# A change to a kernel

A Trainium2 kernel in raw Bass. Each change is traced through the code before it is run; then its result is given, and at the end why.

## The inputs

From the reference program:

~~~python
kernel_name = 'mk_decoder_postln_d1_seqx_r8_305cf8'
~~~

The reference program's inputs, by name, type and shape:

~~~text
x: float32 [2, 512, 128]
ctx_1024: float32 [2, 154, 128]
L0_attn_Wq: float32 [128, 128]
L0_attn_Wk: float32 [128, 128]
L0_attn_Wv: float32 [128, 128]
L0_attn_Wo: float32 [128, 128]
L0_attn_bo: float32 [128]
L0_xattn_Wq: float32 [128, 128]
L0_xattn_bq: float32 [128]
L0_xattn_Wk: float32 [128, 128]
L0_xattn_bk: float32 [128]
L0_xattn_Wv: float32 [128, 128]
L0_xattn_bv: float32 [128]
L0_xattn_Wo: float32 [128, 128]
L0_xattn_bo: float32 [128]
L0_ffn_gate_w: float32 [15, 128]
L0_ffn_fc1_w: float32 [15, 256, 128]
L0_ffn_fc1_b: float32 [15, 256]
L0_ffn_geglu_mult: float32 [15, 128]
L0_ffn_fc2_w: float32 [15, 128, 128]
L0_ffn_fc2_b: float32 [15, 128]
L0_ffn_s_fc1_w: float32 [512, 128]
L0_ffn_s_fc1_b: float32 [512]
L0_ffn_s_geglu_mult: float32 [256]
L0_ffn_s_fc2_w: float32 [128, 256]
L0_ffn_s_fc2_b: float32 [128]
~~~

## The kernel

This version passes the check below. Parts that the changes do not touch are left out, as marked.

~~~python
from contextlib import ExitStack
import concourse.bass as bass
from concourse import mybir
F32 = mybir.dt.float32
F32R = mybir.dt.float32r
BF16 = mybir.dt.bfloat16
ALU = mybir.AluOpType
ACT = mybir.ActivationFunctionType
AX = mybir.AxisListType
P = 128
D = 128
B, N = 2, 512
NT = B * N // P
TPB = N // P
H, DH = 16, 8
NS = 154
C2 = NS - P
QA = N - NS
QB0 = QA - 2 * P
QB = P - QB0
G = 4
E = 15
U = 17
LNEPS = 1e-5
EPS = 1e-6
NEG = -1e10
PAD = -3e38
SCALE = DH ** -0.5
UPL = 4
R = 4
WSPLIT = P
HK = [0,3,6,1,2,3,6,2,3,6]
XA, XB, XC, XD, XE, XF, XG, XH, XI = 5, 8, 1, 14, 0, 5, 8, 9, 1
LAG = 3
assert QB == C2 and QB0 + QB == P and U == 1 + UPL * 4
def build(nc, x, xT, ctxT, wA, boA, wqs, wks, bqs, bks, wv, bv, wo, wop, boX, gateT, w1T, b1, mult,
          w2T, b2, comb_dram, out):
    with ExitStack() as ctx:
        def sb(name, shape, dt=F32):
            return ctx.enter_context(nc.sbuf_tensor(name, shape, dt))
        def sem(name):
            return ctx.enter_context(nc.semaphore(name))
        bank = [ctx.enter_context(nc.psum_tensor(f"bank{i}", [P, 512], F32)) for i in range(8)]
        ident = sb("ident", [P, P])
        ident16 = sb("ident16", [P, P], BF16)
        identr = sb("identr", [P, P], F32R)
        headmask = sb("headmask", [P, P])
        selD = sb("selD", [P, P])
        maskf = sb("maskf", [P, 2, P])
        maskS = sb("maskS", [P, P], BF16)
        maskT = sb("maskT", [P, P], BF16)
        lomask = sb("lomask", [P, 2])
        mcol = sb("mcol", [P, 1])
        x_sb = sb("x_sb", [P, NT, D])
        xT_sb = sb("xT_sb", [P, NT * P])
        wA_sb = sb("wA_sb", [P, 4 * D])
        ctx_sb = sb("ctx_sb", [P, B * NS])
        bo_bc = sb("bo_bc", [P, 3, D])
        wqs_sb = sb("wqs_sb", [P, G, P])
        wks_sb = sb("wks_sb", [P, G, P])
        bqk_sb = sb("bqk_sb", [P, 2, G])
        wv_sb = sb("wv_sb", [P, D])
        wo_sb = sb("wo_sb", [P, D])
        wop_sb = sb("wop_sb", [P, G, D])
        gate_sb = sb("gate_sb", [P, 16])
        w1_sb = sb("w1_sb", [P, U, 2 * P])
        b1_sb = sb("b1_sb", [P, U, 2])
        mult_sb = sb("mult_sb", [P, U])
        w2_sb = sb("w2_sb", [P, U, D])
        b2_sb = sb("b2_sb", [16, D])
        ek = sb("ek", [P, 4, 2, P])
        ksb = sb("ksb", [P, NT, P])
        vsb = sb("vsb", [P, NT, P + 1])
        eq = sb("eq", [P, B, N])
        qT = sb("qT", [P, B, N])
        bd = sb("bd", [P, B, P + H])
        rden = sb("rden", [P, 4, 2, H])
        osb = sb("osb", [P, 4, 2, P])
        oT = sb("oT", [P, 2, 4, P])
        xb = sb("xb", [P, NT, D])
        y = sb("y", [P, NT, D])
        st = sb("st", [P, NT, 6])
        mv = sb("mv", [P, NT, 2])
        lnv = sb("lnv", [P, NT])
        rstd = sb("rstd", [P, NT])
        x1 = sb("x1", [P, NT, D])
        x1b = osb[:].rearrange("p i t d -> p (i t) d")
        epsc = sb("epsc", [P, 1])
        vx = sb("vx", [P, B, 2, D])
        va = sb("va", [P, B, 2, H, 32])
        mvT = sb("mvT", [P, B])
        mv_bc = sb("mv_bc", [P, B, P])
        mv_t2 = sb("mv_t2", [P, B, P])
        cb = sb("cb", [P, B, D])
        fullk = sb("fullk", [P, G, B * NS])
        fullq = fullk
        stacks = sb("stacks", [P, 2, G, B * NS], F32R)
        hisk = sb("hisk", [P, G, B * NS], F32R)
        hisq = hisk
        ks = stacks[:, 0, :, :]
        qs = stacks[:, 1, :, :]
        x1T = sb("x1T", [P, B, NS])
        mA = sb("mA", [P, B, H])
        mB = sb("mB", [P, B, H])
        mmA = sb("mmA", [P, G, P])
        mmB = sb("mmB", [P, G, P])
        pT1 = sb("pT1", [P, B, H, NS])
        pT2 = sb("pT2", [P, B, H, C2])
        oraw = sb("oraw", [P, B, G, NS])
        rdx = fullk[:].rearrange("p g (b n) -> p (g b n)", b=B).rearrange("p (b g n) -> p b g n", b=B, g=G)
        on = sb("on", [P, B, G, 2 * P])
        st2 = sb("st2", [P, NT, 6])
        mv2 = sb("mv2", [P, NT, 2])
        lnv2 = sb("lnv2", [P, NT])
        rstd2 = sb("rstd2", [P, NT])
        y2 = x_sb
        x2 = xb
        x2hi = sb("x2hi", [P, B, N], F32R)
        x2lo = sb("x2lo", [P, B, N], F32R)
        ghi = sb("ghi", [P, 16], F32R)
        glo = sb("glo", [P, 16], F32R)
        LG = E + 5
        lg = sb("lg", [P, NT, LG])
# ... lines 124 to 164 left out
        S = {n: sem(n) for n in names}
        slot_filled = [[sem(f"slot_filled{s}{j}") for j in range(UPL)] for s in range(B)]
        block = ctx.enter_context(nc.Block())
        PAIRS = [(2, 3), (6, 7), (0, 1), (4, 5)]
        POS = {t: 2 * i + j for i, pr in enumerate(PAIRS) for j, t in enumerate(pr)}
        NUMBANK = [4, 5, 0, 1]
        KSTBANK = [7, 2, 3, 6]
        WOBANK = [6, 7]
        ORDER2 = [0, 1, 4, 5, 2, 3, 6, 7]
        HALF = [ORDER2[0:4], ORDER2[4:8]]
        X2BANK = [7, 7]
        WOXBANK = [1, 5]
        OUTBANK = [4, 5]
        WALK = [(0, 7, False), (7, 15, True), (15, 22, False), (22, 30, True), (30, 2 * U, False)]
        def walk(engine, item, after={}):
            for n0, n1, loop in WALK:
                if not loop:
                    for n in range(n0, n1):
                        item(n, n // U, n % U, n)
                        for step in after.get(n, ()):
                            step()
                else:
                    with engine.Fori(0, (n1 - n0) // UPL) as i:
                        for j in range(UPL):
                            item(UPL * i + (n0 + j), n0 // U, UPL * i + (n0 + j - U * (n0 // U)), n0 + j)
        def hooks(*steps):
            after = {}
            for n, step in steps:
                after.setdefault(n, []).append(step)
            return after
        def PE_AFTER(wo_x, attended_x2, router, comb_transposes, y_transposes):
            return hooks((HK[0], lambda: wo_x(1)), (HK[1], attended_x2), (HK[2], lambda: router(1)),
                         (15, lambda: comb_transposes(1)), (20, lambda: y_transposes(0)))
        def back(n, s, u, k):
            if isinstance(n, int):
                return n - k, (n - k) // U, (n - k) % U
            return n - k, s, u - k
        def slot(k):
            return k // G, k % G
# ... lines 204 to 243 left out
        def _(pe):
# ... lines 245 to 263 left out
            def kstack(g):
                mm(bank[KSTBANK[g]][:, 0:B * NS], wks_sb[:, g, :], ctx_sb[:], start=True, stop=True).then_inc(S["kst_mm"], 1)
# ... lines 266 to 277 left out
            def num(i):
                b = PAIRS[i][0] // TPB
                pe.wait_ge(S["q_ready"], b + 1)
                pe.wait_ge(S["bdk_ready"], b + 1)
                if i == 2:
                    pe.wait_ge(S["bdk_ready"], B)
                if i < 2:
                    pe.wait_ge(S["q_ready"], i + 1)
                for j, t in enumerate(PAIRS[i]):
                    r = mm(bank[NUMBANK[i]][:, j * 256:j * 256 + P + H], qT[:, b, (t % TPB) * P:(t % TPB + 1) * P],
                           bd[:, b, :], start=True, stop=True)
                r.then_inc(S["num_mm"], 1)
            def o_transposes(i):
                pe.wait_ge(S["o_ready"], i + 1)
                if i == 0:
                    pe.wait_ge(S["c_ident"], 1)
                    pe.wait_ge(S["kst_full"], 2)
                if i == 2:
                    pe.wait_ge(S["kst_full"], 3)
                for j in range(2):
                    c = (i % 2) * 2 + j
                    r = nc.tensor.transpose(bank[2 + i // 2][:, c * P:(c + 1) * P], osb[:, i, j, :], ident[:])
                if i % 2:
                    r.then_inc(S["oT_mm"], 1)
            def wo_a(h):
                pe.wait_ge(S["oT_ready"], h + 1)
                if h == 0:
                    pe.wait_ge(S["kst_full"], 4)
                else:
                    pe.wait_ge(S["cb_ready"], 1)
                for c in range(4):
                    r = mm(bank[WOBANK[h]][:, c * P:(c + 1) * P], oT[:, h, c, :], wA_sb[:, 3 * D:4 * D], start=True, stop=True)
                r.then_inc(S["wo_mm"], 1)
# ... lines 311 to 316 left out
            for b in range(B):
                mm(bank[7][:, b:b + 1], vx[:, b, 0, :], mcol[:], start=True, stop=False)
                i = mm(bank[7][:, b:b + 1], vx[0:C2, b, 1, :], mcol[0:C2, :], start=False, stop=True)
            i.then_inc(S["mean_mm"], 1)
            o_transposes(1)
# ... lines 322 to 348 left out
            def scores(n):
# ... lines 350 to 354 left out
                for j in range(2):
                    v, g = slot(2 * c + j)
                    rows = slice(32 * v, 32 * v + 32)
                    mm(bk[:, j * NS:(j + 1) * NS], qs[rows, g, q0 + QB:q0 + NS], ks[rows, g, q0:q0 + NS],
                       start=(j == 0), stop=False, skip_group_check=True, tile_position=(32 * v, 0))
                for j in range(2):
                    v, g = slot(2 * c + j)
                    rows = slice(32 * v, 32 * v + 32)
                    b0 = 2 * NS + j * C2
                    mm(bk[0:QB, b0:b0 + C2], qs[rows, g, q0:q0 + QB], ks[rows, g, q0:q0 + C2],
                       start=False, stop=False, skip_group_check=True, tile_position=(32 * v, 0))
                mm(bk[0:QB, 2 * NS:2 * NS + 2 * C2].rearrange("p (h n) -> p h n", h=2), ident16[0:QB, 0:QB],
                   maskS[0:QB, 0:C2].unsqueeze(1).broadcast_to([QB, 2, C2]), start=False, stop=False, skip_group_check=True)
                mm(bk[:, 0:2 * NS].rearrange("p (h n) -> p h n", h=2)[:, :, C2:NS], ident16[:],
                   maskS[:].unsqueeze(1).broadcast_to([P, 2, P]), start=False, stop=True, skip_group_check=True)\
                    .then_inc(S["s_mm"], 1)
            def max_transposes(b):
                pe.wait_ge(S["mlo_ready"], 2 * (b + 1))
                if b:
                    pe.wait_ge(S["lg_ready"], 1)
                    pe.wait_ge(S["x2lo_ready"], 1)
                for g in range(G):
                    o = bank[6 + g // 2][:, (g % 2) * NS:(g % 2 + 1) * NS]
                    nc.tensor.transpose(o[:, 0:QB], mmB[0:QB, g, :], ident[0:QB, 0:QB])
                    r = nc.tensor.transpose(o[:, QB:NS], mmA[:, g, :], ident[:])
                r.then_inc(S["mt_mm"], 1)
            def scores_T(n):
# ... lines 382 to 387 left out
                for j in range(2):
                    v, g = slot(2 * c + j)
                    rows = slice(32 * v, 32 * v + 32)
                    mm(bk[:, j * NS:(j + 1) * NS], ks[rows, g, q0:q0 + P], qs[rows, g, q0:q0 + NS],
                       start=(j == 0), stop=False, skip_group_check=True, tile_position=(32 * v, 0))
                for j in range(2):
                    v, g = slot(2 * c + j)
                    rows = slice(32 * v, 32 * v + 32)
                    b0 = 2 * NS + j * C2
                    mm(bk[0:C2, b0:b0 + C2], ks[rows, g, q0 + P:q0 + NS], qs[rows, g, q0 + P:q0 + NS],
                       start=False, stop=False, skip_group_check=True, tile_position=(32 * v, 0))
                mm(bk[0:C2, 2 * NS:2 * NS + 2 * C2].rearrange("p (h n) -> p h n", h=2), ident16[0:C2, 0:C2],
                   maskT[0:C2, 0:C2].unsqueeze(1).broadcast_to([C2, 2, C2]), start=False, stop=False, skip_group_check=True)
                mm(bk[:, 0:2 * NS].rearrange("p (h n) -> p h n", h=2)[:, :, 0:P], ident16[:],
                   maskT[:].unsqueeze(1).broadcast_to([P, 2, P]), start=False, stop=True, skip_group_check=True)\
                    .then_inc(S["sT_mm"], 1)
            def pv(b, u):
                pe.wait_ge(S["p_ready"], 2 * (8 * b + 2 * u + 2))
                pe.wait_ge(S["va_ready"], 1 + 2 * B)
                if b == 1 and u == 0:
                    pe.wait_ge(S["oraw_ready"], 2)
                o = bank[4 + u // 2][:, (u % 2) * NS:(u % 2 + 1) * NS]
                for w in range(G):
                    k = G * u + w
                    mm(o[32 * w:32 * w + 32, :], va[:, b, 0, k, :], pT1[:, b, k, :], start=(u % 2 == 0), stop=False,
                       skip_group_check=True, tile_position=(0, 32 * w))
                for w in range(G):
                    k = G * u + w
                    r = mm(o[32 * w:32 * w + 32, P:NS], va[0:C2, b, 1, k, :], pT2[0:C2, b, k, :], start=False, stop=True,
                           skip_group_check=True, tile_position=(0, 32 * w))
                r.then_inc(S["pv_mm"], 1)
            def den_bc(b):
                pe.wait_ge(S["c_selD"], 1)
                for hf in range(2):
                    pe.wait_ge(S["oraw_ready"], 2 * b + hf + 1)
                    pe.wait_ge(S["cT_ready"], 1)
                    if b:
                        pe.wait_ge(S["rln_ready"], 2)
                    mm(bank[6 + hf][:, 0:2 * NS], selD[:], oraw[:, b, 2 * hf:2 * hf + 2, :].rearrange("p u n -> p (u n)"),
                       start=True, stop=True).then_inc(S["db_mm"], 1)
            def wo_x(b):
                pe.wait_ge(S["on_ready"], 2 * (b + 1))
                pe.wait_ge(S["ld_wop"], 16)
                pe.wait_ge(S["m_ready"], 32)
                if b:
                    pe.wait_ge(S["oraw_ready"], 4)
                for j in range(2):
                    o = bank[WOXBANK[b]][:, j * P:(j + 1) * P]
                    if j == 0:
                        mm(o, mv_t2[:, b, :], wo_sb[:], start=True, stop=False)
                    for u in range(G):
                        r = mm(o, on[:, b, u, j * P:(j + 1) * P], wop_sb[:, u, :], start=(u == 0 and j == 1),
                               stop=(u == G - 1))
                r.then_inc(S["wox_mm"], 1)
            def x2_transposes(s, part):
                if s:
                    pe.wait_ge(S["rln_ready"], 4)
                for c in (2 * part, 2 * part + 1):
                    pe.wait_ge(S["x2_ready"], 4 * s + c + 1)
                    r = nc.tensor.transpose(bank[X2BANK[s]][:, c * P:(c + 1) * P], x2[:, HALF[s][c], :], ident[:])
                if part:
                    r.then_inc(S["x2T_mm"], 1)
            def router(s):
                pe.wait_ge(S["x2hi_ready"], s + 1)
                pe.wait_ge(S["x2lo_ready"], s + 1)
                pe.wait_ge(S["g_lo"], 1)
                if s:
                    pe.wait_ge(S["rln_ready"], 4)
                for c in range(TPB):
                    o = bank[6][:, c * 16:(c + 1) * 16]
                    q = slice(c * P, (c + 1) * P)
                    mm(o, x2hi[:, s, q], ghi[:], start=True, stop=False)
                    mm(o, x2hi[:, s, q], glo[:], start=False, stop=False)
                    r = mm(o, x2lo[:, s, q], ghi[:], start=False, stop=True)
                r.then_inc(S["lg_mm"], 1)
            def comb_transposes(s):
                pe.wait_ge(S["comb_ready"], s + 1)
                if s == 0:
                    pe.wait_ge(S["qm_ready"], 4)
                for c in range(TPB):
                    r = nc.tensor.transpose(bank[7][0:16, c * P:(c + 1) * P], comb[:, s * TPB + c, :], ident[:])
                r.then_inc(S["cT_mm"], 1)
            for n in range(9):
                scores(n)
            max_transposes(0)
            scores(9)
            for c in range(8):
                scores_T(c)
                if c < 6:
                    scores(10 + c)
                if c >= 3 and c % 2:
                    pv(0, (c - 3) // 2)
                if c == XA:
                    pe.wait_ge(S["qm_ready"], 2)
                    x2_transposes(0, 0)
                    x2_transposes(0, 1)
                if c == XB:
                    router(0)
            if XB == 8:
                router(0)
            max_transposes(1)
            for c in range(8):
                scores_T(8 + c)
                if c == XC:
                    comb_transposes(0)
                if c == 1:
                    pv(0, 3)
                if c == 3:
                    den_bc(0)
                if c == 6:
                    wo_x(0)
                if c >= 3 and c % 2:
                    pv(1, (c - 3) // 2)
            pv(1, 3)
            den_bc(1)
            def fc1(n, s, r):
                pe.wait_ge(S["w1hi_ready"], n + 1)
                pe.wait_ge(S["w1lo_ready"], n + 1)
                pe.wait_ge(S["w1glo_ready"], n + 1)
                for part, (c, signal) in enumerate(((slice(P, 2 * P), "g_mm"), (slice(0, P), "h_mm"))):
                    bk = bank[2 * part + r % 2]
                    if r >= 2:
                        pe.wait_ge(S["gelu_done" if part == 0 else "a_ready"], n - 1)
                    mm(bk[:], w1hi[:, r % R, c], x2hi[:, s, :], start=True, stop=False)
                    mm(bk[:], w1hi[:, r % R, c], x2lo[:, s, :], start=False, stop=False)
                    mm(bk[:], w1lo[:, r % R, c], x2hi[:, s, :], start=False, stop=True).then_inc(S[signal], 1)
            def fc2(n, s, r, last=False):
                pe.wait_ge(S["w2lo_ready"], n + 1)
                pe.wait_ge(S["alo_ready"], n + 1)
                o = bank[OUTBANK[s]][:]
                mm(o, w2hi[:, r % R, :], ahi[:, r % R, :], start=False, stop=False, skip_group_check=True)
                mm(o, w2hi[:, r % R, :], alo[:, r % R, :], start=False, stop=False, skip_group_check=True)
                i = mm(o, w2lo[:, r % R, :], ahi[:, r % R, :], start=False, stop=last, skip_group_check=True)
                i.then_inc(S["fc2_mm"], 1)
            def residual(s):
                mm(bank[OUTBANK[s]][:], identr[:], x2hi[:, s, :], start=True, stop=False, skip_group_check=True)
                mm(bank[OUTBANK[s]][:], identr[:], x2lo[:, s, :], start=False, stop=False, skip_group_check=True)
            def gated_bias(s):
                pe.wait_ge(S["cT_ready"], s + 1)
                pe.wait_ge(S["ld_small"], 48)
                mm(bank[OUTBANK[s]][:], b2_sb[:], combT[:, s, :], start=False, stop=False, skip_group_check=True)
            def y_transposes(s):
                pe.wait_ge(S[f"yT{s}_ready"], 1)
                for k in range(TPB):
                    r = nc.tensor.transpose(bank[6 + s][:, k * P:(k + 1) * P], yT[:, s, k * P:(k + 1) * P], ident[:])
                r.then_inc(S["yt_mm"], 1)
            def ffn_item(n, s, u, r):
                if isinstance(n, int) and n % U == 0 and n:
                    pe.wait_ge(S["y2_ready"], 2)
                    residual(1)
                    gated_bias(1)
                fc1(n, s, r)
                if r >= LAG:
                    m, ms, _ = back(n, s, u, LAG)
                    fc2(m, ms, r - LAG, last=isinstance(m, int) and m == U - 1)
            def attended_x2():
                x2_transposes(1, 0)
                x2_transposes(1, 1)
            pe.wait_ge(S["c_ident16"], 2)
            residual(0)
            gated_bias(0)
            pe.wait_ge(S["p_ready"], 32)
            pe.wait_ge(S["y2_ready"], 1)
            walk(pe, ffn_item, PE_AFTER(wo_x, attended_x2, router, comb_transposes, y_transposes))
            for m in range(2 * U - LAG, 2 * U):
                fc2(m, 1, m, last=(m == 2 * U - 1))
            y_transposes(1)
        @block.gpsimd
        def _(pool):
            pool.memset(vsb[:, :, P:P + 1], 1.0).then_inc(S["c_misc"], 1)
            pool.memset(mcol[:], 1.0 / NS).then_inc(S["c_misc"], 1)
            pool.memset(epsc[:], LNEPS).then_inc(S["c_misc"], 1)
            pool.memset(headmask[:], 1.0).then_inc(S["c_headmask"], 1)
            pool.memset(ident[:], 0.0).then_inc(S["c_zero"], 1)
            pool.wait_ge(S["c_headmask"], 1)
            hm = headmask[:].rearrange("p (h d) -> p h d", d=DH)
            pool.affine_select(out=hm, in_=hm, compare_op=ALU.is_ge, fill=0.0, base=0,
                               pattern=[[-DH, H], [0, DH]], channel_multiplier=1).then_inc(S["c_headmask"], 1)
            pool.wait_ge(S["c_headmask"], 2)
            pool.affine_select(out=hm, in_=hm, compare_op=ALU.is_ge, fill=0.0, base=DH - 1,
                               pattern=[[DH, H], [0, DH]], channel_multiplier=-1).then_inc(S["c_headmask"], 1)
            pool.wait_ge(S["c_zero"], 1)
            pool.affine_select(out=ident[:], in_=ident[:], compare_op=ALU.not_equal, fill=1.0, base=0,
                               pattern=[[-1, P]], channel_multiplier=1).then_inc(S["c_ident"], 1)
            pool.memset(mv_t2[:], 0.0).then_inc(S["c_mvt0"], 1)
            pool.wait_ge(S["ld_x"], 16)
            pool.wait_ge(S["ld_bias"], 80)
            for t0, t1 in PAIRS:
                pool.tensor_tensor(xb[:, t0:t1 + 1, :], x_sb[:, t0:t1 + 1, :],
                                   bo_bc[:, 0:1, :].broadcast_to([P, 2, D]), ALU.add).then_inc(S["xb_ready"], 1)
            pool.memset(maskf[:], 0.0).then_inc(S["c_maskf"], 1)
            pool.memset(selD[:], 0.0).then_inc(S["c_selD0"], 1)
            pool.wait_ge(S["c_maskf"], 1)
            pool.affine_select(out=maskf[:, 0, :], in_=maskf[:, 0, :], compare_op=ALU.is_ge, fill=NEG, base=0,
                               pattern=[[-1, P]], channel_multiplier=1).then_inc(S["c_maskf"], 1)
            pool.affine_select(out=maskf[:, 1, :], in_=maskf[:, 1, :], compare_op=ALU.is_ge, fill=NEG, base=0,
                               pattern=[[1, P]], channel_multiplier=-1).then_inc(S["c_maskf"], 1)
            pool.wait_ge(S["c_selD0"], 1)
            sd = selD[:].rearrange("p (w c) -> p w c", c=32)
            pool.affine_select(out=sd, in_=sd, compare_op=ALU.not_equal, fill=1.0, base=-DH,
# ... lines 588 to 616 left out
            def w1lo_stage(n, u, r):
                pool.wait_ge(S["w1hi_ready"], n + 1)
                pool.tensor_tensor(w1lo[:, r % R, 0:WSPLIT], w1_sb[:, bass.ds(u, 1), 0:WSPLIT].rearrange("p a n -> p (a n)"),
                                   w1hi[:, r % R, 0:WSPLIT].bitcast(F32), ALU.subtract).then_inc(S["w1lo_ready"], 1)
# ... lines 621 to 643 left out
        def _(dve):
# ... lines 645 to 672 left out
            def kfull(g):
                dve.wait_ge(S["kst_mm"], g + 1)
                dve.tensor_scalar(fullk[:, g, :], bank[KSTBANK[g]][:, 0:B * NS], bqk_sb[:, 1, g:g + 1], None, add_)                    .then_inc(S["kst_full"], 1)
            def normalise(i):
                dve.wait_ge(S["num_mm"], i + 1)
                o = bank[NUMBANK[i]][:].rearrange("p (t n) -> p t n", t=2)
                dve.tensor_scalar(rden[:, i, :, :], o[:, :, P:P + H], EPS, None, add_).then_inc(S["den_ready"], 1)
                dve.wait_ge(S["den_ready"], i + 1)
                dve.reciprocal(rden[:, i, :, :], rden[:, i, :, :]).then_inc(S["rden_ready"], 1)
                dve.wait_ge(S["rden_ready"], i + 1)
                dve.tensor_tensor(osb[:, i, :, :].rearrange("p t (h d) -> p t h d", h=H),
                                  o[:, :, 0:P].rearrange("p t (h d) -> p t h d", h=H),
                                  rden[:, i, :, :].unsqueeze(3).broadcast_to([P, 2, H, DH]), mul_).then_inc(S["o_ready"], 1)
# ... lines 686 to 701 left out
            def stats(src, st_, mv_, tiles, n0, s_st, s_mv):
                for t in tiles:
                    dve.bn_stats(st_[:, t, :], src(t)).then_inc(S[s_st], 1)
                for n, t in enumerate(tiles):
                    dve.wait_ge(S[s_st], n0 + n + 1)
                    dve.bn_aggr(mv_[:, t, :], st_[:, t, :]).then_inc(S[s_mv], 1)
            def apply(dst, src, mv_, rs, tiles, signal):
                for t in tiles:
                    dve.tensor_scalar(dst[:, t, :], src(t), mv_[:, t, 0:1], rs[:, t:t + 1], sub_, mul_).then_inc(S[signal], 1)
            def first_norm(h):
                dve.wait_ge(S["wo_mm"], h + 1)
                for q in range(2):
                    i = 2 * h + q
                    t = PAIRS[i][0]
                    dve.wait_ge(S["xb_ready"], i + 1)
                    dve.tensor_tensor(y[:, t:t + 2, :], bank[WOBANK[h]][:, q * 256:(q + 1) * 256].rearrange("p (t d) -> p t d", t=2),
                                      xb[:, t:t + 2, :], add_).then_inc(S["y_ready"], 1)
                dve.wait_ge(S["y_ready"], 2 * h + 2)
                stats(lambda t: y[:, t, :], st, mv, PAIRS[2 * h] + PAIRS[2 * h + 1], 4 * h, "st_done", "mv_ready")
            def first_apply(h):
                dve.wait_ge(S["rstd_ready"], h + 1)
                apply(x1, lambda t: y[:, t, :], mv, rstd, PAIRS[2 * h] + PAIRS[2 * h + 1], "x1_ready")
# ... lines 724 to 740 left out
            def maxima(n):
                b, c = divmod(n, 8)
                bk = bank[n % 2]
                dve.wait_ge(S["s_mm"], n + 1)
                dve.tensor_reduce(mA[:, b, 2 * c:2 * c + 2], bk[:, 0:2 * NS].rearrange("p (h n) -> p h n", h=2), AX.X, ALU.max)                    .then_inc(S["m_ready"], 1)
                dve.tensor_reduce(mB[0:QB, b, 2 * c:2 * c + 2], bk[0:QB, 2 * NS:2 * NS + 2 * C2].rearrange("p (h n) -> p h n", h=2),
                                  AX.X, ALU.max).then_inc(S["m_ready"], 1)
# ... lines 748 to 767 left out
            def second_norm(tiles, n0):
                stats(lambda t: y2[:, t, :], st2, mv2, tiles, n0, "st2_done", "mv2_ready")
            def second_apply(tiles, n):
                dve.wait_ge(S["rstd2_ready"], n)
                apply(x2, lambda t: y2[:, t, :], mv2, rstd2, tiles, "x2_ready")
            def w1glo_stage(n, u, r):
                dve.wait_ge(S["w1hi_ready"], n + 1)
                dve.tensor_tensor(w1lo[:, r % R, WSPLIT:], w1_sb[:, bass.ds(u, 1), WSPLIT:].rearrange("p a n -> p (a n)"),
                                  w1hi[:, r % R, WSPLIT:].bitcast(F32), sub_).then_inc(S["w1glo_ready"], 1)
            def b1g_stage(n, u, r):
                dve.tensor_copy(b1g[:, r % R:r % R + 1], b1_sb[:, bass.ds(u, 1), 1:2].rearrange("p a b -> p (a b)"))\
                    .then_inc(S["b1g_ready"], 1)
            def w2lo_stage(n, u, r):
                dve.wait_ge(S["w2hi_ready"], n + 1)
                dve.scalar_tensor_tensor(out=w2lo[:, r % R, :], in0=w2_sb[:, bass.ds(u, 1), :].rearrange("p a n -> p (a n)"),
                                         scalar=mult_sb[:, bass.ds(u, 1)], in1=w2hi[:, r % R, :].bitcast(F32), op0=mul_, op1=sub_)\
                    .then_inc(S["w2lo_ready"], 1)
            def o_normalise(b):
                dve.wait_ge(S["c_on0"], 1)
                for hf in range(2):
                    dve.wait_ge(S["rdx_ready"], 2 * b + hf + 1)
                    dve.tensor_tensor(on[:, b, 2 * hf:2 * hf + 2, QB0:2 * P], oraw[:, b, 2 * hf:2 * hf + 2, :],
                                      rdx[:, b, 2 * hf:2 * hf + 2, :], mul_).then_inc(S["on_ready"], 1)
            def attended(b, apply_=True):
                dve.wait_ge(S["wox_mm"], b + 1)
                dve.wait_ge(S["x1b_ready"], 2 * b + 2)
                t = b * TPB + 2
                dve.tensor_tensor(y2[:, t:t + 2, :], bank[WOXBANK[b]][:, 0:2 * P].rearrange("p (t d) -> p t d", t=2), x1b[:, t:t + 2, :], add_)                    .then_inc(S["y2_ready"], 1)
                dve.wait_ge(S["y2_ready"], b + 1)
                second_norm((t, t + 1), 4 + 2 * b)
                if apply_:
                    second_apply((t, t + 1), 2 + b)
            def x2_split(b):
                dve.wait_ge(S["x2hi_ready"], b + 1)
                dve.tensor_tensor(x2lo[:, b, :], bank[X2BANK[b]][:], x2hi[:, b, :].bitcast(F32), sub_).then_inc(S["x2lo_ready"], 1)
            def gates_logits(b):
                T = slice(b * TPB, (b + 1) * TPB)
                dve.wait_ge(S["lg_mm"], b + 1)
                dve.wait_ge(S["c_lg0"], 2)
                dve.tensor_copy(lg[:, T, 0:E], bank[6][:, 0:TPB * 16].rearrange("p (t e) -> p t e", e=16)[:, :, 0:E])                    .then_inc(S["lg_ready"], 1)
            def gates(b):
                T = slice(b * TPB, (b + 1) * TPB)
                dve.wait_ge(S["lg_ready"], b + 1)
                for t in range(b * TPB, (b + 1) * TPB):
                    dve.max(top[:, t, :], lg[:, t, 0:E]).then_inc(S["top_ready"], 1)
                dve.wait_ge(S["top_ready"], TPB * (b + 1))
                dve.tensor_copy(vals[:, T, 0:3], top[:, T, 0:3]).then_inc(S["vals_ready"], 1)
                dve.tensor_tensor(dl[:, T, :], lg[:, T, 0:E], top[:, T, 0:1].broadcast_to([P, TPB, E]), sub_).then_inc(S["dl_ready"], 1)
                dve.wait_ge(S["vals_ready"], b + 1)
                for t in range(b * TPB, (b + 1) * TPB):
                    dve.match_replace(rep[:, t, :], vals[:, t, :], lg[:, t, :], PAD).then_inc(S["rep_ready"], 1)
                dve.wait_ge(S["rep_ready"], TPB * (b + 1))
                dve.tensor_tensor(sel[:, T, :], rep[:, T, 0:E], lg[:, T, 0:E], ALU.not_equal).then_inc(S["sel_ready"], 1)
                dve.wait_ge(S["el_ready"], b + 1)
                dve.wait_ge(S["sel_ready"], b + 1)
                dve.tensor_tensor(em[:, T, :], el[:, T, :], sel[:, T, :], mul_).then_inc(S["em_ready"], 1)
                dve.tensor_reduce(zs[:, T], el[:, T, :], AX.X, add_).then_inc(S["zs_ready"], 1)
                dve.wait_ge(S["em_ready"], b + 1)
                dve.tensor_reduce(s3[:, T], em[:, T, :], AX.X, add_).then_inc(S["s3_ready"], 1)
                dve.wait_ge(S["s3_ready"], b + 1)
                dve.wait_ge(S["zs_ready"], b + 1)
                dve.scalar_tensor_tensor(out=dn[:, T], in0=zs[:, T], scalar=1e-20, in1=s3[:, T], op0=mul_, op1=add_)                    .then_inc(S["dn_ready"], 1)
                dve.wait_ge(S["dn_ready"], b + 1)
                dve.reciprocal(rd[:, T], dn[:, T]).then_inc(S["rd_ready"], 1)
                dve.wait_ge(S["rd_ready"], b + 1)
                dve.wait_ge(S["c_comb0"], 1)
                dve.tensor_tensor(comb[:, T, 0:E], em[:, T, :], rd[:, T].unsqueeze(2).broadcast_to([P, TPB, E]), mul_)                    .then_inc(S["comb_ready"], 1)
            for n in range(8):
                maxima(n)
                if n == 4:
                    dve.wait_ge(S["ld_gate"], 16)
                    dve.wait_ge(S["c_gate0"], 1)
                    dve.tensor_copy(ghi[:], gate_sb[:]).then_inc(S["g_hi"], 1)
                    dve.wait_ge(S["g_hi"], 1)
                    dve.tensor_tensor(glo[:], gate_sb[:], ghi[:].bitcast(F32), sub_).then_inc(S["g_lo"], 1)
                    dve.tensor_copy(identr[:], ident[:]).then_inc(S["c_ident16"], 1)
            maxima_split(0, 0)
            maxima(8)
            maxima_split(0, 1)
            for n in range(9, 16):
                maxima(n)
                if n == 9:
                    dve.wait_ge(S["y2a_ready"], 4)
                    second_norm((0, 1, 4, 5), 0)
                if n == 10:
                    second_apply((0, 1, 4, 5), 1)
                if n == XD:
                    x2_split(0)
            maxima_split(1, 0)
            if XE == 0:
                gates_logits(0)
            maxima_split(1, 1)
            if XE == 1:
                gates_logits(0)
            gates(0)
            dve.wait_ge(S["ld_small"], 48)
            dve.wait_ge(S["ld_w1"], 16)
            dve.wait_ge(S["ld_w2"], 16)
            b1g_stage(0, 0, 0)
            b1g_stage(1, 1, 1)
            for n in range(R):
                w1glo_stage(n, n, n)
                w2lo_stage(n, n, n)
            o_normalise(0)
            attended(0)
            o_normalise(1)
            def act_product(n, u, r):
                dve.wait_ge(S["gc_ready"], n + 1)
                dve.wait_ge(S["h_mm"], n + 1)
                if r >= 2:
                    dve.wait_ge(S["alo_ready"], n - 1)
                dve.scalar_tensor_tensor(out=a[:, r % 2, :], in0=bank[2 + r % 2][:],
                                         scalar=b1_sb[:, bass.ds(u, 1), 0:1].rearrange("p a b -> p (a b)"),
                                         in1=gl[:, r % 2, :], op0=add_, op1=mul_).then_inc(S["a_ready"], 1)
            def act_lo(n, r):
                dve.wait_ge(S["ahi_ready"], n + 1)
                dve.tensor_tensor(alo[:, r % R, :], a[:, r % 2, :], ahi[:, r % R, :].bitcast(F32), sub_)\
                    .then_inc(S["alo_ready"], 1)
            def dve_item(n, s, u, r):
                static = isinstance(n, int)
                if r >= 1:
                    m, _, mu = back(n, s, u, 1)
                    act_product(m, mu, r - 1)
                if r >= 2:
                    m, _, mu = back(n, s, u, 2)
                    act_lo(m, r - 2)
                if r >= 2:
                    m, _, mu = back(n, s, u, 2)
                    if r - 2 >= R:
                        w2lo_stage(m, mu, r - 2)
                    if not static or n + 2 < 2 * U:
                        m, _, mu = back(n, s, u, -2)
                        w1glo_stage(m, mu, r + 2)
                        dve.wait_ge(S["gelu_done"], n - 1)
                if not static or n + 2 < 2 * U:
                    m, _, mu = back(n, s, u, -2)
                    b1g_stage(m, mu, r + 2)
            def third_norm(b):
                dve.wait_ge(S["yt_mm"], b + 1)
                T = range(b * TPB, (b + 1) * TPB)
                src = lambda t: bank[6 + t // TPB][:, (t % TPB) * P:(t % TPB + 1) * P]
                stats(src, st3, mv3, T, 4 * b, "st3_done", "mv3_ready")
            def third_apply(b):
                T = range(b * TPB, (b + 1) * TPB)
                src = lambda t: bank[6 + t // TPB][:, (t % TPB) * P:(t % TPB + 1) * P]
                dve.wait_ge(S["rstd3_ready"], b + 1)
                apply(res, src, mv3, rstd3, T, "res_ready")
            walk(dve, dve_item, hooks((HK[3], lambda: attended(1, apply_=False)), (HK[4], lambda: second_apply((6, 7), 3)),
                                      (HK[5], lambda: x2_split(1)), (HK[6], lambda: (gates_logits(1), gates(1))), (21, lambda: third_norm(0))))
            n = 2 * U - 1
            act_lo(n - 1, n - 1)
            w2lo_stage(n - 1, U - 2, n - 1)
            w2lo_stage(n, U - 1, n)
            act_product(n, U - 1, n)
            act_lo(n, n)
            third_apply(0)
            third_norm(1)
            third_apply(1)
        @block.scalar
        def _(act):
            def A(out, in_, f, **kw):
                return nc.scalar.activation(out, in_, f, **kw)
            act.preload_act_table_set("natural_log_exp_and_others")
            for b in range(B):
                act.dma_start(xT_sb[:, b * N:(b + 1) * N], xT[:, b * N:(b + 1) * N]).then_inc(S[f"ld_xT{b}"], 16)
            for i in range(4):
                o = bank[i][:].rearrange("p (t n) -> p t n", t=2)
                act.wait_ge(S["kv_mm"], i + 1)
                A(ek[:, i, :, :], o[:, :, 0:P], ACT.Exp).then_inc(S["ek_done"], 1)
                A(vsb[:, 2 * i:2 * i + 2, 0:P], o[:, :, P:2 * P], ACT.Copy).then_inc(S["v_ready"], 1)
            for b in range(B):
                act.wait_ge(S["q_mm"], b + 1)
                A(eq[:, b, :], bank[4 + b][:], ACT.Exp).then_inc(S["eq_done"], 1)
            def rsqrt(mv_view, ln_view, rs_view, n, names):
                act.wait_ge(S["c_misc"], 3)
                A(ln_view, mv_view, ACT.Ln, bias=epsc[:, 0:1]).then_inc(S[names[0]], 1)
                act.wait_ge(S[names[0]], n)
                A(rs_view, ln_view, ACT.Exp, scale=-0.5).then_inc(S[names[1]], 1)
            def tiles_of(tensor, k0):
                return tensor[:].rearrange("p (b k) -> p b k", b=B)[:, :, k0:k0 + 2]
            def var_of(tensor, k0):
                return tensor[:].rearrange("p (b k) s -> p b k s", b=B)[:, :, k0:k0 + 2, 1]
            for h in range(2):
                act.wait_ge(S["oT_mm"], h + 1)
                A(oT[:, h, :, :].rearrange("p c n -> p (c n)"), bank[2 + h][:], ACT.Copy).then_inc(S["oT_ready"], 1)
            act.wait_ge(S["mv_ready"], 4)
            rsqrt(var_of(mv, 2), tiles_of(lnv, 2), tiles_of(rstd, 2), 1, ("lnv_done", "rstd_ready"))
            for b in range(B):
                act.wait_ge(S["x1T_mm"], b + 1)
                A(x1T[:, b, :], bank[4 + b][:, QB0:2 * P], ACT.Copy).then_inc(S["x1T_ready"], 1)
            act.wait_ge(S["mv_ready"], 8)
            rsqrt(var_of(mv, 0), tiles_of(lnv, 0), tiles_of(rstd, 0), 2, ("lnv_done", "rstd_ready"))
            act.wait_ge(S["lomask_ready"], 2)
            for g in range(G):
                act.wait_ge(S["qst_full"], g + 1)
                A(hisq[:, g, :], fullq[:, g, :], ACT.Copy, scale=lomask[:, 0:1]).then_inc(S["qst_his"], 1)
            def probabilities(n):
                b, c = divmod(n, 8)
                bk = bank[2 + n % 2]
                act.wait_ge(S["sT_mm"], n + 1)
                A(pT1[:, b, 2 * c:2 * c + 2, :], bk[:, 0:2 * NS].rearrange("p (h n) -> p h n", h=2), ACT.Exp).then_inc(S["p_ready"], 1)
                A(pT2[0:C2, b, 2 * c:2 * c + 2, :], bk[0:C2, 2 * NS:2 * NS + 2 * C2].rearrange("p (h n) -> p h n", h=2), ACT.Exp)                    .then_inc(S["p_ready"], 1)
            def o_copy(b, hf):
                act.wait_ge(S["pv_mm"], 4 * b + 2 * hf + 2)
                A(oraw[:, b, 2 * hf:2 * hf + 2, :], bank[4 + hf][:, 0:2 * NS].rearrange("p (u n) -> p u n", u=2), ACT.Copy)                    .then_inc(S["oraw_ready"], 1)
            def attended_rsqrt(b):
                t = slice(b * TPB + 2, b * TPB + 4)
                act.wait_ge(S["mv2_ready"], 6 + 2 * b)
                rsqrt(mv2[:, t, 1], lnv2[:, t], rstd2[:, t], 2 + b, ("lnv2_done", "rstd2_ready"))
            def x2_hi(b):
                act.wait_ge(S["x2T_mm"], b + 1)
                A(x2hi[:, b, :], bank[X2BANK[b]][:], ACT.Copy).then_inc(S["x2hi_ready"], 1)
            def gate_exp(b):
                T = slice(b * TPB, (b + 1) * TPB)
                act.wait_ge(S["dl_ready"], b + 1)
                A(el[:, T, :], dl[:, T, :], ACT.Exp).then_inc(S["el_ready"], 1)
            def comb_copy(s):
                act.wait_ge(S["cT_mm"], s + 1)
                A(combT[:, s, :], bank[7][0:16, :], ACT.Copy).then_inc(S["cT_ready"], 1)
            def den_inverse(b):
                for hf in range(2):
                    act.wait_ge(S["db_mm"], 2 * b + hf + 1)
                    if b == 0:
                        act.wait_ge(S["qs_ready"], G)
                    A(rdx[:, b, 2 * hf:2 * hf + 2, :], bank[6 + hf][:, 0:2 * NS].rearrange("p (u n) -> p u n", u=2), ACT.Ln)\
                        .then_inc(S["rln_ready"], 1)
                for hf in range(2):
                    act.wait_ge(S["rln_ready"], 2 * b + hf + 1)
                    A(rdx[:, b, 2 * hf:2 * hf + 2, :], rdx[:, b, 2 * hf:2 * hf + 2, :], ACT.Exp, scale=-1.0)\
                        .then_inc(S["rdx_ready"], 1)
            def w1hi_stage(u, r):
                A(w1hi[:, r % R, :], w1_sb[:, bass.ds(u, 1), :].rearrange("p a n -> p (a n)"), ACT.Copy).then_inc(S["w1hi_ready"], 1)
            def w2hi_stage(u, r):
                A(w2hi[:, r % R, :], w2_sb[:, bass.ds(u, 1), :].rearrange("p a n -> p (a n)"), ACT.Copy,
                  scale=mult_sb[:, bass.ds(u, 1)]).then_inc(S["w2hi_ready"], 1)
            for n in range(16):
                probabilities(n)
                if n == XI:
                    act.wait_ge(S["mv2_ready"], 4)
                    rsqrt(var_of(mv2, 0), tiles_of(lnv2, 0), tiles_of(rstd2, 0), 1, ("lnv2_done", "rstd2_ready"))
                if n == XF:
                    x2_hi(0)
                if n == XG:
                    gate_exp(0)
                if n == XH:
                    comb_copy(0)
                if n == 7:
                    o_copy(0, 0)
                if n == 7:
                    act.wait_ge(S["ld_w1"], 16)
                    act.wait_ge(S["ld_w2"], 16)
                    act.wait_ge(S["ld_small"], 48)
                    for r in range(R):
                        w1hi_stage(r, r)
                        w2hi_stage(r, r)
                if n == 9:
                    o_copy(0, 1)
                if n == 11:
                    den_inverse(0)
                if n == 14:
                    attended_rsqrt(0)
            o_copy(1, 0)
            o_copy(1, 1)
            den_inverse(1)
            def gelu(n, r):
                act.wait_ge(S["g_mm"], n + 1)
                act.wait_ge(S["b1g_ready"], n + 1)
                A(gl[:, r % 2, :], bank[r % 2][:], ACT.Gelu, bias=b1g[:, r % R:r % R + 1]).then_inc(S["gelu_done"], 1)
            def act_hi(n, r):
                act.wait_ge(S["a_ready"], n + 1)
                if r >= R:
                    act.wait_ge(S["fc2_mm"], n - R + 1)
                A(ahi[:, r % R, :], a[:, r % 2, :], ACT.Copy).then_inc(S["ahi_ready"], 1)
            def act_item(n, s, u, r):
                if r >= 2:
                    m, _, mu = back(n, s, u, 2)
                    act_hi(m, r - 2)
                    if r - 2 >= R:
                        w2hi_stage(mu, r - 2)
                gelu(n, r)
                if r >= 2 and (not isinstance(n, int) or n + 2 < 2 * U):
                    _, _, mu = back(n, s, u, -2)
                    w1hi_stage(mu, r + 2)
            def with_exp_table(step):
                act.preload_act_table_set("natural_log_exp_and_others")
                step()
                act.preload_act_table_set("gelu_and_others")
            def yT_copy():
                act.wait_ge(S["fc2_mm"], U)
                A(yT[:, 0, :], bank[OUTBANK[0]][:], ACT.Copy).then_inc(S["yT0_ready"], 1)
            def third_rsqrt(b):
                t = slice(b * TPB, (b + 1) * TPB)
                act.wait_ge(S["mv3_ready"], 4 * b + 4)
                rsqrt(mv3[:, t, 1], lnv3[:, t], rstd3[:, t], b + 1, ("lnv3_done", "rstd3_ready"))
            def comb_copy_store():
                comb_copy(1)
                act.wait_ge(S["cT_ready"], 2)
                act.dma_start(comb_dram[:, 1, :], combT[0:E, 1, :]).then_inc(S["comb_stored1"], 16)
            act.preload_act_table_set("gelu_and_others")
            walk(act, act_item, hooks((HK[7], lambda: with_exp_table(lambda: attended_rsqrt(1))), (HK[8], lambda: x2_hi(1)),
                                      (HK[9], lambda: with_exp_table(lambda: gate_exp(1))), (15, comb_copy_store),
                                      (20, yT_copy)))
            m = 2 * U - 1
            act_hi(m - 1, m - 1)
            w2hi_stage(U - 2, m - 1)
            w2hi_stage(U - 1, m)
            act.preload_act_table_set("natural_log_exp_and_others")
            act_hi(m, m)
            third_rsqrt(0)
            act.wait_ge(S["fc2_mm"], 2 * U)
            A(yT[:, 1, :], bank[OUTBANK[1]][:], ACT.Copy).then_inc(S["yT1_ready"], 1)
            third_rsqrt(1)
def kernel(**inputs):
    import numpy as np
    import concourse.bacc as bacc
    from concourse.bass_utils import run_bass_kernel_spmd as run
    I = {k: np.asarray(v) for k, v in inputs.items()}
    c = np.ascontiguousarray
    def stacked(w, last):
        w = w.reshape(w.shape[:-1] + (G, G, 1, DH))
        w = np.concatenate([w, w, w, np.broadcast_to(np.asarray(last, w.dtype), w.shape)], axis=-2)
        return w.reshape(w.shape[:-4] + (G, P))
    none, ones = np.zeros(DH), np.arange(DH) < 2
    wq, wk = I["L0_xattn_Wq"], I["L0_xattn_Wk"]
    wo = I["L0_xattn_Wo"]
    wop = np.zeros((G, 32, G, D), wo.dtype)
    wop[:, 0:DH, :, :] = wo.reshape(G, G, DH, D).transpose(0, 2, 1, 3)
    f1, s1 = I["L0_ffn_fc1_w"], I["L0_ffn_s_fc1_w"]
    s1 = s1.reshape(2, 2, P, D).transpose(1, 0, 2, 3).reshape(2, 2 * P, D)
    sb1 = I["L0_ffn_s_fc1_b"].reshape(2, 2, P).transpose(1, 0, 2)
    f2, s2 = I["L0_ffn_fc2_w"], I["L0_ffn_s_fc2_w"]
    s2 = s2.reshape(D, 2, P).transpose(1, 0, 2)
    arrays = {
        "x": c(I["x"]),
        "xT": c(I["x"].transpose(2, 0, 1).reshape(D, B * N)),
        "ctxT": c(I["ctx_1024"].transpose(2, 0, 1).reshape(D, B * NS)),
        "wA": c(np.concatenate([I["L0_attn_W" + n].T for n in "qkvo"], axis=1)),
        "boA": c(I["L0_attn_bo"]),
        "wqs": c(stacked(wq, none)),
        "wks": c(stacked(wk, none)),
        "bqs": c(stacked(I["L0_xattn_bq"], none).T),
        "bks": c(stacked(I["L0_xattn_bk"], ones).T),
        "wv": c(I["L0_xattn_Wv"]),
        "bv": c(I["L0_xattn_bv"]),
        "wo": c(wo),
        "wop": c(wop.reshape(P, G, D)),
        "boX": c(I["L0_xattn_bo"]),
        "gateT": c(I["L0_ffn_gate_w"].T),
        "w1T": c(np.concatenate([s1, f1]).transpose(2, 0, 1)),
        "b1": c(np.concatenate([sb1, I["L0_ffn_fc1_b"].reshape(E, 2, P)]).transpose(2, 0, 1)),
        "mult": c(np.concatenate([I["L0_ffn_s_geglu_mult"].reshape(2, P), I["L0_ffn_geglu_mult"]]).T),
        "w2T": c(np.concatenate([s2, f2]).transpose(2, 0, 1)),
        "b2": c(np.concatenate([I["L0_ffn_fc2_b"], I["L0_ffn_s_fc2_b"][None]])),
    }
    nc = bacc.Bacc("TRN2", target_bir_lowering=False, num_devices=1)
    args = {n: nc.dram_tensor(n + "_d", v.shape, mybir.dt.from_np(v.dtype), kind="ExternalInput").ap() for n, v in arrays.items()}
    comb_dram = nc.dram_tensor("comb_d", (E, B, N), F32, kind="Internal").ap()
    out = nc.dram_tensor("out_d", (B, N, D), F32, kind="ExternalOutput").ap()
# ... lines 1126 to 1129 left out
~~~

## The check

Each version is built for the chip and then run in the instruction-level simulator with its race detector on. The run must end, and the outputs must be finite and agree with the reference within bounds. A version can fail by a data race, a semaphore race, a deadlock, NaN or inf, wrong values, a read of memory that it has not written, or a refusal by the build. The simulator fills memory that was never written with NaN and refuses most reads of bytes that still belong to an earlier tile.

## Change 1, to the kernel above

~~~diff
--- before.py
+++ after.py
@@ -30,7 +30,7 @@
 R = 4
 WSPLIT = P
 HK = [0,3,6,1,2,3,6,2,3,6]
-XA, XB, XC, XD, XE, XF, XG, XH, XI = 5, 8, 1, 14, 0, 5, 8, 9, 1
+XA, XB, XC, XD, XE, XF, XG, XH, XI, XJ, XK = 5, 8, 4, 14, 0, 5, 8, 12, 1, 6, 15
 LAG = 3
 assert QB == C2 and QB0 + QB == P and U == 1 + UPL * 4
 def build(nc, x, xT, ctxT, wA, boA, wqs, wks, bqs, bks, wv, bv, wo, wop, boX, gateT, w1T, b1, mult,
@@ -494,7 +494,7 @@
                     pv(0, 3)
                 if c == 3:
                     den_bc(0)
-                if c == 6:
+                if c == XJ:
                     wo_x(0)
                 if c >= 3 and c % 2:
                     pv(1, (c - 3) // 2)
@@ -869,8 +869,12 @@
                 w1glo_stage(n, n, n)
                 w2lo_stage(n, n, n)
             o_normalise(0)
-            attended(0)
+            attended(0, apply_=False)
+            if XK < 17:
+                second_apply((2, 3), 2)
             o_normalise(1)
+            if XK == 17:
+                second_apply((2, 3), 2)
             def act_product(n, u, r):
                 dve.wait_ge(S["gc_ready"], n + 1)
                 dve.wait_ge(S["h_mm"], n + 1)
@@ -1024,11 +1028,15 @@
                     o_copy(0, 1)
                 if n == 11:
                     den_inverse(0)
-                if n == 14:
+                if n == XK:
                     attended_rsqrt(0)
             o_copy(1, 0)
             o_copy(1, 1)
+            if XK == 16:
+                attended_rsqrt(0)
             den_inverse(1)
+            if XK == 17:
+                attended_rsqrt(0)
             def gelu(n, r):
                 act.wait_ge(S["g_mm"], n + 1)
                 act.wait_ge(S["b1g_ready"], n + 1)
~~~

### Trace

1. The diff, hunk by hunk.
   - Constants: XC goes from 1 to 4, XH from 9 to 12, and XJ = 6 and XK = 15 are new. XC places `comb_transposes(0)` on PE (bank 7, `comb`, `cT_mm`). XH places `comb_copy(0)` on ACT (bank 7, `combT`, `cT_ready`).
   - PE: `if c == 6` becomes `if c == XJ` for `wo_x(0)` (bank 1, `wox_mm`).
   - DVE: `attended(0)` becomes `attended(0, apply_=False)` followed by `second_apply((2, 3), 2)` under `XK < 17`; another copy sits under `XK == 17` (`x2`, `x2_ready`, `rstd2_ready`).
   - ACT: `attended_rsqrt(0)` moves from n == 14 to n == XK = 15, with branches for XK 16 and 17 (`mv2`, `lnv2`, `rstd2`).

2. Hunk 2, `wo_x(0)`. XJ is 6, so `c == XJ` holds on the same trip as `c == 6` did. Nothing in its place on PE changes.

3. Hunk 3, DVE. The old `attended(0)` ended with `second_apply((t, t + 1), 2 + b)`, where `t = b * TPB + 2` = 2 and b = 0, so the call was `second_apply((2, 3), 2)`. The new code makes that call directly after `attended(0, apply_=False)`, because XK = 15 is below 17. The `XK == 17` branch is not taken. The instruction stream on DVE is the same: `y2_ready` 1, then the statistics, then `rstd2_ready >= 2`, then two applies.

4. Hunk 4, ACT. Is `attended_rsqrt(0)` still emitted exactly once? In `for n in range(16)`, n == 15 is the last trip, so it comes after `probabilities(15)`; the branches for 16 and 17 are dead. It waits for `mv2_ready >= 6`, which DVE supplies after `wox_mm >= 1`. The producer `wo_x(0)` sits on PE at c = 6, which is before `scores_T(15)`. `rstd2_ready` reaches 2 by this call, since the first came at n == XI = 1. Then `o_copy(1, 0)` follows on ACT. No wait that DVE holds before `attended(0)` depends on it. The move by itself closes no cycle.

5. Hunk 1, PE side, XC = 4. The second score loop on PE, by hand:
   - c = 0: `scores_T(8)`.
   - c = 1: `scores_T(9)`, then formerly `comb_transposes(0)`, then `pv(0, 3)`.
   - c = 3: `scores_T(11)`, then `den_bc(0)`, then `pv(1, 0)`.
   - c = 4: `scores_T(12)`, now followed by `comb_transposes(0)`.

   Thus `den_bc(0)` used to come two trips after `comb_transposes(0)`, and now comes one trip before it. Does anything in `den_bc` depend on that order?

6. `den_bc(0)` contains, inside its loop over hf and without a condition on b:
   `pe.wait_ge(S["cT_ready"], 1)`.
   The increment is in `comb_copy`: `act.wait_ge(S["cT_mm"], s + 1)`, then the copy of `bank[7][0:16, :]` with `.then_inc(S["cT_ready"], 1)`. In turn `cT_mm` is raised only by `comb_transposes`, `r.then_inc(S["cT_mm"], 1)`. The wait protects bank 7, which `den_bc` writes through `bank[6 + hf]` at hf = 1, from an overwrite before the comb copy has read it.

   With the new order, PE at c = 3 stops on `cT_ready >= 1` with the semaphore at 0. It can reach 1 only after `cT_mm >= 1`, and that increment belongs to a transpose that PE issues at c = 4, behind the stalled wait. PE takes its instructions in order, so it waits on its own later work.

7. Could another source raise `cT_ready` or `cT_mm` early? `comb_transposes` is called with s = 0 at `c == XC` and with s = 1 from the hook at n = 15 in the FFN walk, which is later still. `comb_copy` is called at `n == XH` and in `comb_copy_store`, also in that walk. Lines of the gpsimd block are left out, so they are not seen; the printed uses count the semaphore as one per comb copy (`gated_bias` waits for `s + 1`, `comb_copy_store` waits for 2 after `comb_copy(1)`), which leaves no place for an extra increment. The pairing is one transpose group to one copy.

8. Is the ACT side a second cycle? In the ACT loop, `if n == XH: comb_copy(0)` now comes at n = 12. At n = 11, `den_inverse(0)` runs `act.wait_ge(S["db_mm"], 2 * b + hf + 1)`, that is `db_mm >= 1`. `db_mm` comes from `den_bc(0)`, which needs `cT_ready >= 1`, which needs `comb_copy(0)` at n = 12 on the same ACT queue behind that wait. So even if `comb_transposes(0)` stood earlier on PE, XH = 12 behind `den_inverse(0)` at 11 would stop ACT and PE against each other. In the old version XH = 9 came before n = 11 and XC = 1 before c = 3, so both chains were open.

9. Is the stall reached, or does something fail before it? PE up to `scores_T(11)` is the unchanged sequence. ACT up to n = 9 loses only `comb_copy(0)` and otherwise continues: `o_copy(0, 1)` at n = 9 needs `pv_mm >= 4`, which `pv(0, 3)` at c = 1 supplies. `oraw_ready` therefore reaches 2, and the other waits of `den_bc(0)` can be met. Removing the comb transposes from c = 1 leaves bank 7 idle there rather than shared, so no new access races in this stretch. Bank 7's earlier user in `max_transposes(1)` keeps its place. The bodies of `scores_T` and `maxima_split` are partly left out, but they are not changed.

10. Weighing. The XJ, XK and apply changes are neutral. The moved comb transposes and comb copy each create a wait that only later work on a blocked queue can satisfy, on every schedule. PE halts at c = 3, ACT halts in `den_inverse(0)`, and DVE can never get `wox_mm`. The forecast is a deadlock at `den_bc(0)`, with no data fault ahead of it.

Verdict before the run: it deadlocks (chance of passing: 2 in 100).

### Result

The version deadlocked.

~~~text
DeadlockException: Deadlock detected!
simulate(): machine quiescent with 11 timeline(s) still parked — deadlock:
  Core 0: PE waits for ACT, ACT waits for PE.
  The program has branches, so an instruction said to be still to come may never run.
  Core 0: PE is stuck at I-596 (Matmult, kernel.py:426): cT_ready (Sem222) is 0 and must be >= 1. ACT I-2721 (Activation, kernel.py:933) would add 1, but comes 8 instructions after I-2708, where ACT is stuck; 1 more instruction would add to it.
  Core 0: ACT is stuck at I-2708 (EventSemaphore, just before kernel.py:933): db_mm (Sem192) is 0 and must be >= 1. PE I-596 (Matmult, kernel.py:426) would add 1, but PE is stuck at it; 3 more instructions would add to it.
  Core 0: PL is stuck at I-1325 (EventSemaphore, just before kernel.py:626): pv_mm (Sem190) is 4 and must be >= 8. PE I-610 (Matmult, kernel.py:416) would add 1, but comes 11 instructions after I-596, where PE is stuck; 3 more instructions would add to it.
  Core 0: DVE is stuck at I-1885 (TensorTensor, kernel.py:789): rdx_ready (Sem193) is 0 and must be >= 1. ACT I-2714 (Activation, kernel.py:933) would add 1, but comes 4 instructions after I-2708, where ACT is stuck; 3 more instructions would add to it.
  Core 0: SP is stuck at I-72 (DMACopy, kernel.py:225): cT_ready (Sem222) is 0 and must be >= 1. ACT I-2721 (Activation, kernel.py:933) would add 1, but comes 
~~~

## Trying a fix

Steps 6 and 8 found it: PE I-596 needs `cT_ready` 1 (0), ACT I-2708 needs `db_mm` 1 (0). The repair keeps XC = 4 and XH = 12, reverses bank 7's handover: `den_bc(0)` waits `qm_ready` 4, `comb_transposes(0)` waits `rln_ready` 2.

~~~diff
--- before.py
+++ after.py
@@ -421,7 +421,9 @@
                 for hf in range(2):
                     pe.wait_ge(S["oraw_ready"], 2 * b + hf + 1)
-                    pe.wait_ge(S["cT_ready"], 1)
                     if b:
+                        pe.wait_ge(S["cT_ready"], 1)
                         pe.wait_ge(S["rln_ready"], 2)
+                    else:
+                        pe.wait_ge(S["qm_ready"], 4)
                     mm(bank[6 + hf][:, 0:2 * NS], selD[:], oraw[:, b, 2 * hf:2 * hf + 2, :].rearrange("p u n -> p (u n)"),
                        start=True, stop=True).then_inc(S["db_mm"], 1)
@@ -465,4 +467,5 @@
                 if s == 0:
                     pe.wait_ge(S["qm_ready"], 4)
+                    pe.wait_ge(S["rln_ready"], 2)
                 for c in range(TPB):
                     r = nc.tensor.transpose(bank[7][0:16, c * P:(c + 1) * P], comb[:, s * TPB + c, :], ident[:])
~~~

PE now issues `den_bc(0)` at c = 3, ACT reads banks 6 and 7 at n = 11, and only then do the comb transposes overwrite bank 7 for the copy at n = 12. `den_bc(1)` still waits for that copy. Every wait points to earlier work. The risk is an ordering that `cT_ready` gave silently, above all for `rdx` over `fullk`, or a left-out reader of banks 6 and 7 that `qm_ready` 4 does not cover; both look unlikely. Chance of passing: 87 in 100.

The patched version passed the check.

The pass confirms the reversed handover of bank 7; the patched version was not run on a chip. It cures both waits with `XC` = 4 and `XH` = 12 kept. The comb transposes now wait for ACT's `Ln` reads. That `qm_ready` 4 covers every reader of bank 6 rests on left-out lines. Earlier values of `XC` and `XH` are another place to mend. No run tested either hunk alone.

## Why change 1 failed

The rule comes from the code and the message: a wait cannot be met if the increment that it needs is behind it in its own queue, or depends, through other queues, on work behind it. Before the change, `XC` = 1 kept the transposes ahead of `den_bc(0)` on PE, and `XH` = 9 kept the copy ahead of `den_inverse(0)` on ACT. A chip would hang too: the Trainium skill's page on debugging hangs lists an unsatisfiable set of semaphore waits as a cause (not run).

The trace in hindsight. The forecast of a deadlock was right. Steps 6 and 8 decided it, and both hold. The patched version leaves the new order in place and turns the waits to match it.

One false phrase, in step 9: "PE up to `scores_T(11)` is the unchanged sequence". The four transposes of `comb_transposes(0)`, with their waits on `comb_ready` and `qm_ready`, are gone from c = 1, as the same step later says.

Step 7 inferred the adders with gpsimd lines left out. The message settles it: the copy on ACT and one more instruction add to `cT_ready`.

To carry over. When a placement constant moves a producer within an unrolled loop, compare its new position, on every engine in the chain, with the first wait that needs it, including the order of the `if` lines inside one trip. If two users of a bank change places, a wait between them that now points at later work must go, and the new order must be given by a wait in the other direction where nothing else gives it.
